# Tokenizer, neighbourhood attention, routed experts, decayed attention and soft experts

A Trainium2 kernel in raw Bass, and a series of changes to it. Each change is traced through the code, then its result is given.

The kernel runs a chain of blocks in which each engine has its own instruction stream, and every cross-engine order within a block is a semaphore wait. Most semaphores start with 16 credits from `give_credits`, so `done(n)`, which is n + 17, means that stage n has finished, and waits for negative n pass at once. `unrolled` issues an engine's stages step by step, where a stage with lead L handles item n + L in step n. In `layer_norm`, for 16 rows of [128, 512], the tensor engine's `centre` fills one of three `cen` banks, the vector engine's `move` copies it into `s.z`, and the scalar engine's `squares` fills one of eight `sq` buffers. For each group of four rows, `variance` fills `var`, `deviations` turns it into `rstd`, `spread` broadcasts that into four `wide` banks, and `normalise` scales the rows of `s.z` in place.

## The inputs

The reference program's inputs, by name, type and shape:

~~~text
x: int32 [32, 512]
L0_tok_freq_bands: float32 [32]
L0_tok_w1: float32 [64, 128]
L0_tok_b1: float32 [128]
L0_tok_gamma: float32 [128]
L0_tok_beta: float32 [128]
L0_tok_w2: float32 [128, 64]
L0_tok_b2: float32 [64]
L0_attn_w_qkv: float32 [64, 192]
L0_attn_b_qkv: float32 [192]
L0_attn_w_proj: float32 [64, 64]
L0_attn_b_proj: float32 [64]
L0_ffn_router_w: float32 [8, 64]
L0_ffn_w1: float32 [8, 64, 64]
L0_ffn_b1: float32 [8, 64]
L0_ffn_w2: float32 [8, 64, 64]
L0_ffn_b2: float32 [8, 64]
L1_attn_Wqkv: float32 [64, 192]
L1_attn_bqkv: float32 [192]
L1_ffn_Wr: float32 [64, 8]
L1_ffn_br: float32 [8]
L1_ffn_W1: float32 [8, 64, 64]
L1_ffn_b1: float32 [8, 64]
L1_ffn_g1: float32 [8, 64]
L1_ffn_be1: float32 [8, 64]
L1_ffn_m1: float32 [8, 64]
L1_ffn_v1: float32 [8, 64]
L1_ffn_W2: float32 [8, 64, 64]
L1_ffn_b2: float32 [8, 64]
L1_ffn_g2: float32 [8, 64]
L1_ffn_be2: float32 [8, 64]
L1_ffn_m2: float32 [8, 64]
L1_ffn_v2: float32 [8, 64]
L1_ffn_Wo: float32 [8, 64, 64]
L1_ffn_bo: float32 [8, 64]
~~~

## The kernel

This version passes the check below. Parts that the changes do not touch are left out, as marked.

~~~python
from contextlib import ExitStack
import numpy as np
import concourse.bass as bass
from concourse import mybir
F32 = mybir.dt.float32
F32R = mybir.dt.float32r
BF16 = mybir.dt.bfloat16
I32 = mybir.dt.int32
ALU = mybir.AluOpType
ACT = mybir.ActivationFunctionType
AX = mybir.AxisListType.X
NB, T, D = 32, 512, 64
NP = NB // 2
HID = 2 * D
NF = D // 2
NE = 8
EP = NE // 2
NH, DH = 8, 8
HL = NH // 2
ROUTES = 32
KW, DIL = 31, 2
TG = T // DIL
QT = 32
NT = TG // QT
WIN = 64
LN_EPS = 1e-5
BN_EPS = 1e-3
NEG = -1.0e30
ALPHA = 0.99
def window_start(t):
    return min(max(t * QT - KW // 2, 0), TG - WIN)
CONST_PARTS = [("ident", 128), ("dft", 4 * 2 * NF), ("shift", T), ("center", 128), ("mean64", 32), ("select", 128), ("mean128", 128),
               ("decay", 128), ("chunk_q", 128), ("chunk_k", 1), ("winmask", 4 * WIN), ("headmask", HL), ("vmask", 18), ("rank", NE),
               ("pick", EP * 128), ("moe_b2", 2)]
CONST_AT = {}
# ... lines 36 to 39 left out
CONST_COLS = _at
FIRST_CONST = CONST_AT["center"][0]
def constants():
# ... lines 43 to 47 left out
    c["select"] = np.tile(np.kron(np.eye(32, 2), np.ones((1, D))), (4, 1))
# ... lines 49 to 65 left out
    c["winmask"] = np.tile(mask.transpose(1, 0, 2).reshape(QT, -1), (4, 1))
# ... lines 67 to 82 left out
def allocate(nc, ctx):
    s = Buffers()
    def sb(name, shape, dt=F32):
        return ctx.enter_context(nc.sbuf_tensor(name, shape, dt))
# ... lines 87 to 127 left out
    s.loaded = ctx.enter_context(nc.semaphore("loaded"))
    s.bn_ready = ctx.enter_context(nc.semaphore("bn_ready"))
# ... lines 130 to 133 left out
COLS = {n: i for i, n in enumerate([
    "gamma", "beta", "tok_b2", "a0_bq", "a0_bk", "a0_bv", "a0_bp", "a1_bq", "a1_bk", "freq"])}
PAIRED = ["moe_b1", "f1_b2", "f1_g2", "f1_be2", "f1_m2", "f1_v2"]
SINGLE = ["f1_b1", "f1_g1", "f1_be1", "f1_m1", "f1_v1"]
WIDTH = {_n: EP for _n in PAIRED} | {_n: NE for _n in SINGLE}
COL_COUNT = 12
# ... lines 140 to 142 left out
def const(s, name, rows=128):
    at, n = CONST_AT[name]
    return s.const[0:rows, at:at + n]
# ... lines 146 to 188 left out
def prepare(nc, s, a):
    with ExitStack() as ctx:
        def sb(name, shape, dt=F32):
            return ctx.enter_context(nc.sbuf_tensor(name, shape, dt))
        def sem(name):
            return ctx.enter_context(nc.semaphore(name))
# ... lines 195 to 207 left out
        ps = [ctx.enter_context(nc.psum_tensor(f"prep_ps{n}", [128, 512], F32)) for n in range(5)]
# ... lines 209 to 213 left out
        SIGNAL, SIGNAL_T, POWER, SINCOS, MAG_T = 1, 11, 17, 22, 24
# ... lines 215 to 221 left out
        def _(pool):
            for t in cleared:
                nc.gpsimd.memset(t[:], 0.0).then_inc(zeroed, 1)
            pool.wait_ge(zeroed, len(cleared))
        @block.sync
        def _(sp):
            sp.dma_start(x_in[:], a["x"]).then_inc(x_loaded, 16)
            for dst, src in w1_loads[:-1]:
                sp.dma_start(dst, src).then_inc(w1_loaded, 16)
            sp.wait_ge(other_loaded, 16 * len(others))
        @block.scalar
        def _(sc):
            sc.dma_start(s.const[:, 0:FIRST_CONST], a["const"][:, 0:FIRST_CONST]).then_inc(const_loaded, 16)
            sc.wait_ge(zeroed, 1)
            for dst, src in w1_loads[-1:]:
                sc.dma_start(dst, src, allow_slow_non_contiguous=True).then_inc(w1_loaded, 16)
            for dst, src in others:
                sc.dma_start(dst, src, allow_slow_non_contiguous=True).then_inc(other_loaded, 16)
            sc.preload_act_table_set("sqrt_and_others")
            sc.wait_ge(dve, POWER)
            nc.scalar.activation(mag[:], power[:], ACT.Sqrt).then_inc(act, 1)
# ... lines 243 to 346 left out
BN_DIAG = 13
CREDITS = 16
def done(n):
    return n + (1 + CREDITS)
def give_credits(eng, *semaphores):
    for sem in semaphores:
        eng.sem_inc(sem, CREDITS)
def row(t, n):
    return t[:, bass.ds(n, 1), :].rearrange("p a b -> p (a b)")
class Step:
    def __init__(self, turn, offset, unroll):
        self.turn, self.offset, self.unroll = turn, offset, unroll
        self.n = turn * unroll + offset
        self.k = offset % unroll
    def of(self, size):
        return self.turn * (self.unroll // size) + self.offset // size
def staggered(eng, count, unroll, *stages):
# ... lines 364 to 374 left out
    for k in range(last * unroll):
        for lead, stage in stages:
            if k + lead < last * unroll:
                stage(Step(turns, k + lead, unroll))
def unrolled(count, unroll, *stages):
    most = max(lead for lead, _ in stages)
    for n in range(-most, count):
        for lead, stage in stages:
            if 0 <= n + lead < count:
                stage(Step((n + lead) // unroll, (n + lead) % unroll, unroll))
# ... lines 385 to 387 left out
def spectral_norm(nc, s, a):
    with ExitStack() as ctx:
        def sb(name, shape, dt=F32):
            return [ctx.enter_context(nc.sbuf_tensor(f"sn_{name}{k}", shape, dt)) for k in range(4)]
        def ps(name):
            return [ctx.enter_context(nc.psum_tensor(f"sn_{name}{k}", [128, T], F32)) for k in range(4)]
        def sem(name):
            return ctx.enter_context(nc.semaphore("sn_" + name))
# ... lines 396 to 402 left out
        def _(pool):
            give_credits(pool, s_wh)
            def weights(at):
                n, k = at.n, at.k
                phase = s.phase[:, bass.ds(n, 1)]
                pool.wait_ge(s_wl, done(n - 4))
                pool.wait_ge(s_hid, done(n - 4))
                nc.gpsimd.tensor_tensor(wh[k][:], s.w1s[:], phase.broadcast_to([128, HID]), ALU.mult).then_inc(s_wh, 1)
            staggered(nc.gpsimd, NB, 4, (0, weights))
            pool.wait_ge(s.loaded, 16 * len(loads))
            nc.gpsimd.tensor_scalar(s.bn_var[:, 0:NE], cols_of(s, "f1_v1"), BN_EPS, None, ALU.add).then_inc(s.bn_ready, 1)
            nc.gpsimd.tensor_scalar(s.bn_var[:, NE:NE + EP], cols_of(s, "f1_v2"), BN_EPS, None, ALU.add).then_inc(s.bn_ready, 1)
        @block.sync
        def _(sp):
            for dst, src in loads:
                sp.dma_start(dst, src, allow_slow_non_contiguous=True).then_inc(s.loaded, 16)
        @block.tensor
        def _(te):
            give_credits(te, s_hid, s_var)
            def hidden(at):
                n, k = at.n, at.k
                te.wait_ge(s_wl, done(n))
                te.wait_ge(s_z, done(n - 4))
                nc.tensor.matmul(hid[k][:], wh[k][:], s.shift[:], start=True, stop=False)
                nc.tensor.matmul(hid[k][:], wl[k][:], s.shift[:], start=False, stop=True).then_inc(s_hid, 1)
            def variance(at):
                n, k = at.n, at.k
                te.wait_ge(s_sq, done(n))
                te.wait_ge(s_ln, done(n - 4))
                nc.tensor.matmul(var[k][:], const(s, "mean128"), sq[k][:], start=True, stop=True).then_inc(s_var, 1)
            staggered(nc.tensor, NB, 4, (2, variance), (4, hidden))
        @block.scalar
        def _(sc):
            sc.preload_act_table_set("natural_log_exp_and_others")
            give_credits(sc, s_sq, s_ln, s_rstd)
            def squares(at):
                n, k = at.n, at.k
                sc.wait_ge(s_hid, done(n))
                sc.wait_ge(s_var, done(n - 4))
                nc.scalar.activation(sq[k][:], hid[k][:], ACT.Square, bias=s.tok_bias[:, bass.ds(n, 1)]).then_inc(s_sq, 1)
            def logarithm(at):
                n, k = at.n, at.k
# ... lines 445 to 447 left out
            def root(at):
# ... lines 449 to 451 left out
                nc.scalar.activation(rstd[k][:], ln[k][:], ACT.Exp, scale=-0.5).then_inc(s_rstd, 1)
            staggered(nc.scalar, NB, 4, (0, root), (1, logarithm), (3, squares))
            sc.wait_ge(s.bn_ready, 2)
            nc.scalar.activation(s.bn_scale, s.bn_var, ACT.Ln).then_inc(s.bn_ready, 1)
# ... lines 456 to 458 left out
        def _(ve):
            give_credits(ve, s_z, s_wl)
            def low(at):
                n, k = at.n, at.k
                ve.wait_ge(s_wh, done(n))
                ve.wait_ge(s_hid, done(n - 4))
                nc.vector.scalar_tensor_tensor(out=wl[k][:], in0=s.w1s[:], scalar=s.phase[:, bass.ds(n, 1)], in1=wh[k][:].bitcast(F32),
                                               op0=ALU.mult, op1=ALU.subtract).then_inc(s_wl, 1)
            def normalise(at):
                n, k = at.n, at.k
                ve.wait_ge(s_rstd, done(n))
                nc.vector.scalar_tensor_tensor(out=row(s.z, n), in0=hid[k][:], scalar=s.tok_bias[:, bass.ds(n, 1)],
                                               in1=rstd[k][:], op0=ALU.add, op1=ALU.mult).then_inc(s_z, 1)
            staggered(nc.vector, NB, 4, (4, low), (0, normalise))
def tokenizer_output(nc, s):
    with ExitStack() as ctx:
        g = [ctx.enter_context(nc.sbuf_tensor(f"to_g{k}", [128, 2, T], F32)) for k in range(4)]
        y = [ctx.enter_context(nc.psum_tensor(f"to_y{k}", [128, T], F32)) for k in range(4)]
        p_scale, p_bias = [ctx.enter_context(nc.psum_tensor("to_" + x, [128, 512], F32)) for x in ("scale", "bias")]
        s_g, s_y, s_h, s_derived, s_last, s_scaled = [ctx.enter_context(nc.semaphore("to_" + x)) for x in ("g", "y", "h", "derived", "last", "scaled")]
        block = ctx.enter_context(nc.Block())
        @block.scalar
        def _(sc):
            give_credits(sc, s_g)
            def gelu(at):
                sc.wait_ge(s_y, done(at.n - 4))
                nc.scalar.activation(g[at.k][:], s.z[:, bass.ds(at.n * 2, 2), :], ACT.Gelu, scale=col(s, "gamma"),
                                     bias=col(s, "beta")).then_inc(s_g, 1)
            staggered(nc.scalar, NP, 4, (0, gelu))
        @block.gpsimd
        def _(pool):
            n = [0]
            def step(ins):
                ins.then_inc(s_derived, 1)
                n[0] += 1
                pool.wait_ge(s_derived, n[0])
            derive_weights(nc, s, step)
        @block.tensor
        def _(te):
            give_credits(te, s_y)
            def product(at):
                te.wait_ge(s_g, done(at.n))
                te.wait_ge(s_h, done(at.n - 4))
                nc.tensor.matmul(y[at.k][0:64, :], s.tok_w2[:], g[at.k][:, 0, :], start=True, stop=True)
                nc.tensor.matmul(y[at.k][64:128, :], s.tok_w2[:], g[at.k][:, 1, :], start=True, stop=True).then_inc(s_y, 1)
            staggered(nc.tensor, NP, 4, (0, product))
            nc.tensor.matmul(p_bias[:, 0:1], s.a0_wp[:], col(s, "a0_bv"), start=True, stop=True).then_inc(s_last, 1)
            te.wait_ge(s_derived, BN_DIAG)
            nc.tensor.matmul(p_scale[:], const(s, "mean128"), s.feat[:], start=True, stop=True).then_inc(s_last, 1)
        @block.vector
        def _(ve):
            give_credits(ve, s_h)
            def bias(at):
                ve.wait_ge(s_y, done(at.n))
                nc.vector.tensor_scalar(row(s.h, at.n), y[at.k][:], col(s, "tok_b2"), None, ALU.add).then_inc(s_h, 1)
            staggered(nc.vector, NP, 4, (0, bias))
            ve.wait_ge(s_last, 1)
            nc.vector.tensor_tensor(col(s, "a0_bp"), p_bias[:, 0:1], col(s, "a0_bp"), ALU.add)
            ve.wait_ge(s_last, 2)
            w2 = s.f1_w2[:].rearrange("p a b -> p (a b)")
            nc.vector.scalar_tensor_tensor(out=w2, in0=p_scale[:], scalar=float(HID), in1=w2, op0=ALU.mult, op1=ALU.mult)
            nc.vector.memset(s.feat[:], 0.0).then_inc(s_scaled, 1)
            ve.wait_ge(s_scaled, 1)
def window_buffers(nc, ctx):
    return [ctx.enter_context(nc.sbuf_tensor(f"na_v{k}", [128, 2 * NT, 2, HL, 18], F32)) for k in range(2)]
def layer_norm(nc, s, tag, features=False, windows=None):
    with ExitStack() as ctx:
        def sb(name, n):
            return [ctx.enter_context(nc.sbuf_tensor(f"{tag}_{name}{k}", [128, T], F32)) for k in range(n)]
        def ps(name, n):
            return [ctx.enter_context(nc.psum_tensor(f"{tag}_{name}{k}", [128, T], F32)) for k in range(n)]
        sq, rstd = sb("sq", 8), sb("rstd", 2)
        cen, var, wide = ps("cen", 3), ps("var", 1)[0], ps("wide", 4)
        s_cen, s_sq, s_moved, s_var, s_ln, s_rstd, s_wide, s_z, s_feat = [ctx.enter_context(nc.semaphore(f"{tag}_s_{x}"))
                                                                         for x in ("cen", "sq", "moved", "var", "ln", "rstd", "wide", "z", "feat")]
        block = ctx.enter_context(nc.Block())
        @block.tensor
        def _(te):
            give_credits(te, s_cen, s_var, s_wide)
            def centre(at):
                te.wait_ge(s_moved, done(at.n - 3))
                nc.tensor.matmul(cen[at.n % 3][:], const(s, "center"), row(s.h, at.n), start=True, stop=True).then_inc(s_cen, 1)
            def variance(at):
                if at.k == 3:
                    te.wait_ge(s_sq, done(at.n))
                    te.wait_ge(s_ln, done(at.of(4) - 1))
                    for j in range(4):
                        mm = nc.tensor.matmul(var[32 * j:32 * j + 32, :], const(s, "mean64"), sq[(at.n - 3 + j) % 8][:], start=True, stop=True,
                                              skip_group_check=True)
                    mm.then_inc(s_var, 1)
            def spread(at):
                if at.k == 3:
                    q = at.of(4)
                    te.wait_ge(s_rstd, done(q))
                    te.wait_ge(s_z, done(4 * q - 1))
                    for j in range(4):
                        r = slice(32 * j, 32 * j + 32)
                        mm = nc.tensor.matmul(wide[j][:], const(s, "select")[r, :], rstd[q % 2][r, :], start=True, stop=True, skip_group_check=True)
                    mm.then_inc(s_wide, 1)
            unrolled(NP, 4, (9, centre), (4, variance), (3, spread))
        @block.scalar
        def _(sc):
            sc.preload_act_table_set("natural_log_exp_and_others")
            give_credits(sc, s_sq, s_ln, s_rstd)
            def squares(at):
                sc.wait_ge(s_moved, done(at.n))
                sc.wait_ge(s_var, done((at.n - 8) // 4))
                nc.scalar.activation(sq[at.n % 8][:], row(s.z, at.n), ACT.Square).then_inc(s_sq, 1)
            def deviations(at):
                if at.k == 3:
                    q = at.of(4)
                    sc.wait_ge(s_var, done(q))
                    sc.wait_ge(s_wide, done(q - 2))
                    nc.scalar.activation(rstd[q % 2][:], var[:], ACT.Ln, bias=s.eps[:]).then_inc(s_ln, 1)
                    sc.wait_ge(s_ln, done(q))
                    nc.scalar.activation(rstd[q % 2][:], rstd[q % 2][:], ACT.Exp, scale=-0.5).then_inc(s_rstd, 1)
            unrolled(NP, 4, (7, squares), (4, deviations))
        @block.vector
        def _(ve):
            give_credits(ve, s_moved, s_z)
            def move(at):
                ve.wait_ge(s_cen, done(at.n))
                nc.vector.tensor_copy(row(s.z, at.n), cen[at.n % 3][:]).then_inc(s_moved, 1)
            def normalise(at):
                ve.wait_ge(s_wide, done(at.of(4)))
                ve.wait_ge(s_sq, done(at.n))
                nc.vector.tensor_tensor(row(s.z, at.n), wide[at.k][:], row(s.z, at.n), ALU.mult).then_inc(s_z, 1)
            unrolled(NP, 4, (8, move), (0, normalise))
        @block.gpsimd
        def _(pool):
            if windows:
                for t in windows:
                    nc.gpsimd.memset(t[:], 0.0).then_inc(s_feat, 1)
                pool.wait_ge(s_feat, 2)
                for t in windows:
                    sums = t[:, :, :, :, 16:18].rearrange("p a b c d -> p (a b c) d")
                    nc.gpsimd.tensor_tensor(sums, sums, const(s, "vmask")[:, 16:18].unsqueeze(1).broadcast_to([128, 2 * NT * NH, 2]), ALU.add)\
                        .then_inc(s_feat, 1)
                pool.wait_ge(s_feat, 4)
            if features:
                give_credits(pool, s_feat)
                def add(at):
                    pool.wait_ge(s_z, done(at.n))
                    pool.wait_ge(s_feat, done(at.n - 1))
                    nc.gpsimd.tensor_tensor(s.feat[:], s.feat[:], row(s.z, at.n), ALU.add).then_inc(s_feat, 1)
                staggered(nc.gpsimd, NP, 4, (0, add))
def neighbourhood_attention(nc, s, v):
    with ExitStack() as ctx:
        def sb(name, shape, dt=F32, n=2):
            return [ctx.enter_context(nc.sbuf_tensor(f"na_{name}{k}", shape, dt)) for k in range(n)]
        def ps(name, shape, n=1):
            return [ctx.enter_context(nc.psum_tensor(f"na_{name}{k}", shape, F32)) for k in range(n)]
        def sem(name):
            return ctx.enter_context(nc.semaphore("na_" + name))
        TURNS = 2 * NP
        GROUPS = 2 * 2 * HL
        kblk = [s.z[:, NP + HL * k:NP + HL * k + HL, :].rearrange("p h (two t) -> p h two t", two=2) for k in range(2)]
        q, kk = sb("q", [128, 2, TG]), sb("k", [128, 2, TG])
        e, et, rowmax = sb("e", [128, GROUPS, WIN]), sb("et", [128, GROUPS // 2, 128]), sb("rowmax", [128, GROUPS])
        rden = sb("rden", [128, GROUPS, 2], n=1)[0]
        on, ot = sb("on", [128, 2, 2, 2, D]), sb("ot", [128, 2, TG])
        p_s = ps("ps", [128, 2, 2, HL * WIN], 2)
        p_t, p_o, p_m = ps("pt", [128, GROUPS // 2, 128])[0], ps("po", [128, 512])[0], ps("pm", [128, 512])[0]
        s_q, s_qd, s_k, s_kd, s_blk, s_v, s_vd, s_score, s_max, s_diff, s_e, s_et, s_etd, s_o, s_rden, s_on, s_ot, s_otd, s_out, s_h = [
# ... lines 623 to 625 left out
        def _(pool):
            give_credits(pool, s_blk)
            def keys_by_head(at):
                if at.k == 0:
                    j = at.of(2)
                    pool.wait_ge(s_kd, done(j))
                    pool.wait_ge(s_score, done(2 * j - 3))
                    for h in range(HL):
                        ins = nc.gpsimd.tensor_tensor(kblk[j % 2][:, h, :, :], kk[j % 2][:],
                                                      const(s, "headmask")[:, h:h + 1].unsqueeze(2).broadcast_to([128, 2, TG]), ALU.mult)
                    ins.then_inc(s_blk, 1)
            unrolled(TURNS, 2, (0, keys_by_head))
        @block.tensor
        def _(te):
            give_credits(te, s_q, s_k, s_v, s_score, s_et, s_o, s_ot, s_out)
            def keys(at):
                if at.k == 0:
                    j = at.of(2)
                    te.wait_ge(s_vd, done(2 * j - 2))
                    te.wait_ge(s_otd, done(j - 3))
                    nc.tensor.matmul(p_m[:], s.a0_wqk[:, 1, :], row(s.z, j), start=True, stop=True).then_inc(s_k, 1)
            def queries(at):
                if at.k == 1:
                    j = at.of(2)
                    te.wait_ge(s_kd, done(j))
                    te.wait_ge(s_h, done(j - 3))
                    nc.tensor.matmul(p_m[:], s.a0_wqk[:, 0, :], row(s.z, j), start=True, stop=True).then_inc(s_q, 1)
            def even_values(at):
                if at.k == 0:
# ... lines 655 to 658 left out
            def window_values(at):
                j, par = at.of(2), at.k
                te.wait_ge(s_vd, done(at.n - 1))
                if par == 0:
                    te.wait_ge(s_qd, done(j))
                    te.wait_ge(s_otd, done(j - 2))
                else:
                    te.wait_ge(s_qd, done(min(j + 1, NP - 1)))
                    te.wait_ge(s_h, done(j - 2))
                by_head = s.a0_wv[:].rearrange("p (x c d) -> p c x d", c=2, d=DH)
                for t in range(NT):
                    first = par + DIL * window_start(t)
                    window = row(s.z, j)[:, first:first + DIL * (WIN - 1) + 1:DIL]
                    for c in range(2):
                        mm = nc.tensor.matmul(p_m[WIN * c:WIN * c + WIN, 64 * t:64 * t + 64], window, by_head[:, c],
                                              start=True, stop=True, skip_group_check=True)
                mm.then_inc(s_v, 1)
            def turn(at):
                if at.k == 1:
                    j = at.of(2)
# ... lines 679 to 681 left out
                    for par in range(2):
                        for half in range(2):
                            mm = nc.tensor.transpose(p_m[:, par * TG + half * 128:par * TG + half * 128 + 128],
                                                     on[j % 2][:, par, half, :, :].rearrange("p b d -> p (b d)"), const(s, "ident"))
                    mm.then_inc(s_ot, 1)
            def project(at):
                if at.k == 1:
                    j = at.of(2)
                    te.wait_ge(s_otd, done(j))
                    te.wait_ge(s_kd, done(min(j + 3, NP - 1)))
                    te.wait_ge(s_vd, done(min(2 * j + 4, TURNS - 1)))
                    nc.tensor.matmul(p_m[:], s.a0_wp[:], ot[j % 2][:].rearrange("p a b -> p (a b)"), start=True, stop=True).then_inc(s_out, 1)
            def scores(at):
                j, par = at.of(2), at.k
                te.wait_ge(s_diff, done(2 * at.n - 1))
                if par == 0:
                    te.wait_ge(s_qd, done(j))
                    te.wait_ge(s_blk, done(j))
                tiles = [(half, c, b, f) for half in range(2) for c in range(4) for b in range(2) for f in range(2)]
                for _, c, b, f in tiles[:16]:
                    r = slice(32 * (2 * b + f), 32 * (2 * b + f) + 32)
                    kind = (0, 1, 1, 2)[c]
                    nc.tensor.matmul(p_s[b][QT * c:QT * c + QT, f, :, :], s.ident_b[r, r], s.winmask[r, kind:kind + 2, :, :],
                                     start=True, stop=False, skip_group_check=True)
                for half, c, b, f in tiles:
                    r = slice(32 * (2 * b + f), 32 * (2 * b + f) + 32)
                    t = 4 * half + c
                    w = window_start(t)
                    mm = nc.tensor.matmul(p_s[b][QT * c:QT * c + QT, f, half, :], q[j % 2][r, par, t * QT:t * QT + QT],
                                          kblk[j % 2][r, :, par, w:w + WIN], start=False, stop=True, skip_group_check=True)
                mm.then_inc(s_score, 1)
            def transposes(b):
                def stage(at):
                    te.wait_ge(s_e, done(2 * at.n + b))
                    te.wait_ge(s_etd, done(2 * at.n + b - 1))
                    for c in range(GROUPS // 2):
                        mm = nc.tensor.transpose(p_t[:, c, :], e[b][:, 2 * c:2 * c + 2, :].rearrange("p h w -> p (h w)"), const(s, "ident"))
                    mm.then_inc(s_et, 1)
                return stage
            def values(b):
                def stage(at):
                    j, par = at.of(2), at.k
                    te.wait_ge(s_etd, done(2 * at.n + b))
                    te.wait_ge(s_on, done(at.n - 1))
                    if b == 0:
                        te.wait_ge(s_vd, done(at.n))
                    for f in range(2):
                        for half in range(2):
                            for c2 in range(2):
                                hp = 2 * f + c2
                                at_col = ((half * 2 + b) * HL + hp) * 18
                                for t in range(4):
                                    mm = nc.tensor.matmul(p_o[QT * t:QT * t + QT, at_col:at_col + 18],
                                                          et[b][:, (f * 2 + half) * 2 + c2, QT * t:QT * t + QT],
                                                          v[j % 2][:, par * NT + 4 * half + t, b, hp, :], start=True, stop=True, skip_group_check=True)
                    mm.then_inc(s_o, 1)
                return stage
            unrolled(TURNS, 2, (3, scores), (3, even_values), (5, queries),
                     (2, transposes(1)), (2, values(0)), (5, keys), (3, odd_values),
                     (2, values(1)), (3, transposes(0)), (0, project), (1, turn))
        @block.scalar
        def _(sc):
            sc.preload_act_table_set("natural_log_exp_and_others")
            give_credits(sc, s_qd, s_kd, s_vd, s_e, s_etd, s_otd)
            def fetch_queries(at):
                if at.k == 1:
                    j = at.of(2)
                    sc.wait_ge(s_q, done(j))
                    sc.wait_ge(s_score, done(2 * j - 3))
                    nc.scalar.activation(q[j % 2][:], p_m[:].rearrange("p (t two) -> p two t", two=2), ACT.Identity, bias=col(s, "a0_bq")).then_inc(s_qd, 1)
            def fetch_keys(at):
                if at.k == 0:
                    j = at.of(2)
                    sc.wait_ge(s_k, done(j))
                    sc.wait_ge(s_blk, done(j - 2))
                    nc.scalar.activation(kk[j % 2][:], p_m[:].rearrange("p (t two) -> p two t", two=2), ACT.Identity, bias=col(s, "a0_bk")).then_inc(s_kd, 1)
            def fetch_even_values(at):
                if at.k == 0:
# ... lines 760 to 763 left out
            def fetch_values(at):
# ... lines 765 to 767 left out
                for c in range(2):
                    hf = slice(WIN * c, WIN * c + WIN)
                    out = v[j % 2][hf, par * NT:par * NT + NT, :, :, DH * c:DH * c + DH]
                    ins = nc.scalar.activation(out.rearrange("p t b h d -> p (t b h) d"), p_m[hf, :].rearrange("p (x d) -> p x d", d=DH), ACT.Copy)
                ins.then_inc(s_vd, 1)
# ... lines 773 to 783 left out
            def fetch_output(at):
                if at.k == 1:
# ... lines 786 to 788 left out
                    nc.scalar.activation(ot[j % 2][:].rearrange("p a b -> p (a b)"), p_m[:], ACT.Copy).then_inc(s_otd, 1)
            unrolled(TURNS, 2, (3, fetch_even_values), (5, fetch_queries), (2, fetch(1)), (3, exponential(0)),
                     (5, fetch_keys), (3, fetch_odd_values), (3, exponential(1)), (3, fetch(0)), (1, fetch_output))
        @block.vector
        def _(ve):
            give_credits(ve, s_max, s_diff, s_rden, s_on, s_h)
            def maximum(b):
                def stage(at):
                    ve.wait_ge(s_score, done(at.n))
                    scored = p_s[b][:].rearrange("p f a (h w) -> p (f a h) w", w=WIN)
                    nc.vector.tensor_reduce(rowmax[b][:], scored, AX, ALU.max).then_inc(s_max, 1)
                    ve.wait_ge(s_max, done(2 * at.n + b))
                    ve.wait_ge(s_et, done(2 * (at.n - 1) + b))
                    nc.vector.tensor_tensor(e[b][:], scored, rowmax[b][:].unsqueeze(2).broadcast_to([128, GROUPS, WIN]), ALU.subtract).then_inc(s_diff, 1)
                return stage
            def normalise(at):
                j, par = at.of(2), at.k
                ve.wait_ge(s_o, done(2 * at.n + 1))
                o = p_o[:, 0:GROUPS * 18].rearrange("p (g d) -> p g d", d=18)
                nc.vector.reciprocal(rden[:], o[:, :, 16:18]).then_inc(s_rden, 1)
                ve.wait_ge(s_rden, done(at.n))
                ve.wait_ge(s_ot, done(j - 2))
                nc.vector.tensor_tensor(on[j % 2][:, par].rearrange("p a b (h c d) -> p (a b h) c d", c=2, d=DH),
                                        o[:, :, 0:16].rearrange("p g (c d) -> p g c d", c=2),
                                        rden[:].unsqueeze(3).broadcast_to([128, GROUPS, 2, DH]), ALU.mult).then_inc(s_on, 1)
            def residual(at):
                if at.k == 1:
                    j = at.of(2)
                    ve.wait_ge(s_out, done(j))
                    h = row(s.h, j).rearrange("p (t two) -> p two t", two=2)
                    nc.vector.scalar_tensor_tensor(out=h, in0=p_m[:].rearrange("p (two t) -> p two t", two=2), scalar=col(s, "a0_bp"),
                                                   in1=h, op0=ALU.add, op1=ALU.add).then_inc(s_h, 1)
            unrolled(TURNS, 2, (3, maximum(0)), (3, maximum(1)), (2, normalise), (0, residual))
def mixture_of_experts(nc, s):
    with ExitStack() as ctx:
        def sb(name, shape, dt=F32, n=2):
            return [ctx.enter_context(nc.sbuf_tensor(f"me_{name}{k}", shape, dt)) for k in range(n)]
        def ps(name, shape, n=1):
            return [ctx.enter_context(nc.psum_tensor(f"me_{name}{k}", shape, F32)) for k in range(n)]
        PAIRS = 4
# ... lines 829 to 831 left out
        high, first_of, second_of, top, gap, w_best, w_next = [
            sb(x, [128, groups] + ([NE] if x == "high" else []), F32R if x == "high" else F32, n=1)[0]
            for x in ("high", "first", "second", "top", "gap", "wbest", "wnext")]
        ct_in = sb("ctin", [128, 4, PAIRS, 2, ROUTES], n=1)[0]
# ... lines 836 to 838 left out
        s_rl, s_lt, s_rt, s_route, s_gap, s_tanh, s_ctin = [ctx.enter_context(nc.semaphore("me_" + x)) for x in (
            "rl", "lt", "rt", "route", "gap", "tanh", "s_ctin")]
        LINKS = 20
        s_zero, s_hz, s_t, s_ct, s_w1, s_c, s_g, s_gw, s_w2, s_h = [
            ctx.enter_context(nc.semaphore("me_" + x)) for x in ("zero", "hz", "t", "ct", "w1", "c", "g", "gw", "w2", "h")]
# ... lines 844 to 848 left out
        def _(pool):
            nc.gpsimd.memset(ct_in[:], 0.0).then_inc(s_zero, 1)
            give_credits(pool, s_hz)
            def tokens(at):
                nc.gpsimd.tensor_tensor(row(s.h, at.n), row(s.h, at.n), row(s.z, at.n), ALU.add).then_inc(s_hz, 1)
            unrolled(NP, 2, (0, tokens))
        @block.tensor
        def _(te):
            give_credits(te, s_t, s_w1, s_c, s_w2, s_rl, s_rt)
            def logits_of(at):
# ... lines 859 to 864 left out
                if at.k == 1:
# ... lines 866 to 868 left out
                    mm.then_inc(s_rt, 1)
            def turn(at):
                if at.k % 8 == 0:
                    two, part = at.of(8), at.k // 8
# ... lines 873 to 878 left out
            def first(at):
# ... lines 880 to 885 left out
                mm.then_inc(s_w1, 1)
            def spread(at):
                slot, ep = where(at)
                routes = ct[at.of(8) % 2]
# ... lines 890 to 931 left out
        def _(ve):
# ... lines 933 to 1005 left out
            def residual(at):
                slot, ep = where(at)
                if ep == EP - 1:
                    i = at.of(4)
                    ve.wait_ge(s_w2, done(at.n))
                    ve.wait_ge(s_hz, done(i))
                    nc.vector.tensor_tensor(row(s.h, i), p_y[slot][:], row(s.h, i), ALU.add).then_inc(s_h, 1)
            unrolled(EP * NP, 16, (1, weigh), (0, residual), (18, router))
CHUNK = 128
CHUNKS = T // CHUNK
def decayed_attention(nc, s):
    with ExitStack() as ctx:
        def sb(name, shape, n=2):
            return [ctx.enter_context(nc.sbuf_tensor(f"da_{name}{k}", shape, F32)) for k in range(n)]
        def ps(name, shape):
            return ctx.enter_context(nc.psum_tensor("da_" + name, shape, F32))
# ... lines 1022 to 1027 left out
        s_zero, s_qk, s_qkd, s_v, s_vd, s_qd, s_s, s_sm, s_w, s_st, s_state, s_y, s_h, *s_zin = [
            ctx.enter_context(nc.semaphore("da_" + x)) for x in ("zero", "qk", "qkd", "v", "vd", "s_qd", "s", "s_sm", "w", "st", "state", "y", "h", "zin0", "zin1")]
# ... lines 1030 to 1034 left out
        def _(sp):
            def fetch(at):
                k, z = at.k, row(s.z, at.n)
                sp.wait_ge(s_qk, done(at.n - 2))
                for x in range(2):
                    sp.dma_start(swapped[k][half[x], :], z[half[1 - x], :]).then_inc(s_zin[k], 16)
            unrolled(NP, 2, (0, fetch))
        @block.gpsimd
        def _(pool):
            nc.gpsimd.memset(state[:], 0.0).then_inc(s_zero, 1)
            give_credits(pool, s_qd)
            def decayed_queries(at):
                pool.wait_ge(s_qkd, done(at.n))
                pool.wait_ge(s_y, done(at.n - 2))
                nc.gpsimd.tensor_tensor(qd[at.k][:].rearrange("p (c n) -> p c n", c=CHUNKS - 1),
                                        q[at.k][:, CHUNK:].rearrange("p (c n) -> p c n", c=CHUNKS - 1),
                                        const(s, "chunk_q").unsqueeze(1).broadcast_to([128, CHUNKS - 1, CHUNK]), ALU.mult).then_inc(s_qd, 1)
            unrolled(NP, 2, (0, decayed_queries))
        @block.tensor
        def _(te):
            give_credits(te, s_qk, s_v, s_s, s_w, s_y)
            def project(at):
                k = at.k
                te.wait_ge(s_zin[k], at.of(2) * 32 + 32)
# ... lines 1059 to 1098 left out
        def _(sc):
            give_credits(sc, s_qkd)
            def fetch(at):
                k = at.k
                sc.wait_ge(s_qk, done(at.n))
                sc.wait_ge(s_s, done(at.n - 2))
                sc.wait_ge(s_qd, done(at.n - 2))
                nc.scalar.activation(q[k][:], p_qk[:, 0, :], ACT.Identity, bias=col(s, "a1_bq"))
                nc.scalar.activation(kk[k][:], p_qk[:, 1, :], ACT.Identity, bias=col(s, "a1_bk")).then_inc(s_qkd, 1)
            unrolled(NP, 2, (0, fetch))
        @block.vector
        def _(ve):
            give_credits(ve, s_vd, s_sm, s_st, s_h)
            ve.sem_inc(s_state, 2 * CREDITS)
            def values(at):
                k = at.k
                ve.wait_ge(s_v, done(at.n))
                ve.wait_ge(s_y, done(at.n - 2))
                fetched = p_v[:].rearrange("p b (c m d) -> p m (b c) d", c=CHUNKS, m=2)
                bias = [s.a1_bvk[:, m, :].unsqueeze(1).broadcast_to([128, 2 * CHUNKS, D]) for m in range(2)]
                nc.vector.tensor_tensor(v[k][:].rearrange("p b c d -> p (b c) d"), fetched[:, 0], bias[0], ALU.add)
                nc.vector.scalar_tensor_tensor(out=kd[k][:].rearrange("p b c d -> p (b c) d"), in0=fetched[:, 1], scalar=const(s, "chunk_k"), in1=bias[1],
                                               op0=ALU.mult, op1=ALU.add).then_inc(s_vd, 1)
# ... lines 1122 to 1127 left out
            def states(at):
# ... lines 1129 to 1133 left out
                for j in range(1, CHUNKS - 1):
                    ve.wait_ge(s_state, 2 * at.n + (2 * CREDITS + j))
                    for b in range(2):
                        ins = nc.vector.scalar_tensor_tensor(out=state[half[b], j, half[b]], in0=state[half[b], j - 1, half[b]], scalar=float(np.float32(ALPHA)) ** CHUNK,
                                                             in1=p_w[half[b], D * j:D * j + D], op0=ALU.mult, op1=ALU.add)
                    ins.then_inc(s_state if j < CHUNKS - 2 else s_st, 1)
            def residual(at):
                ve.wait_ge(s_y, done(at.n))
                nc.vector.tensor_tensor(row(s.h, at.n), p_y[:], row(s.h, at.n), ALU.add).then_inc(s_h, 1)
            ve.wait_ge(s_zero, 1)
            unrolled(NP, 2, (0, decay), (0, states), (1, values), (0, residual))
def soft_router(nc, s):
    with ExitStack() as ctx:
        def sb(name, shape):
            return ctx.enter_context(nc.sbuf_tensor("sr_" + name, shape, F32))
# ... lines 1149 to 1151 left out
        ps = [ctx.enter_context(nc.psum_tensor(f"sr_p{k}", [128, 4, 128], F32)) for k in range(6)]
        s_p, s_v, s_a = [ctx.enter_context(nc.semaphore("sr_" + x)) for x in ("pe", "dve", "act")]
        block = ctx.enter_context(nc.Block())
        @block.tensor
        def _(te):
            for c in range(4):
                nc.tensor.matmul(ps[0][:, c, :], s.feat[:, c * 128:c * 128 + 128], s.f1_wr[:], start=True, stop=True).then_inc(s_p, 1)
            te.wait_ge(s_v, 8)
            for ep in range(EP):
                for c in range(4):
                    nc.tensor.matmul(ps[1 + ep][:, c, :], wide_w[:, c, 2 * ep:2 * ep + 2, :].rearrange("p a b -> p (a b)"), const(s, "ident"),
                                     start=True, stop=True).then_inc(s_p, 1)
            for ep in range(EP):
                te.wait_ge(s_a, ep + 2)
                nc.tensor.matmul(ps[5][:].rearrange("p a b -> p (a b)"), s.f1_wdup[:, ep, :, :].rearrange("p a b -> p (a b)"), s.f1_w[:, ep, :],
                                 start=(ep == 0), stop=(ep == EP - 1)).then_inc(s_p, 1)
        @block.scalar
        def _(sc):
            sc.preload_act_table_set("natural_log_exp_and_others")
            sc.wait_ge(s_v, 4)
            nc.scalar.activation(w[:], logits[:], ACT.Exp).then_inc(s_a, 1)
            for ep in range(EP):
                sc.wait_ge(s_p, 4 + 4 * (ep + 1))
                nc.scalar.activation(s.f1_w[:, ep, :], ps[1 + ep][:].rearrange("p a b -> p (a b)"), ACT.Copy).then_inc(s_a, 1)
            sc.wait_ge(s_p, 24)
            nc.scalar.activation(s.f1_r, ps[5][:].rearrange("p a b -> p (a b)"), ACT.Copy).then_inc(s_a, 1)
# ... lines 1178 to 1197 left out
def soft_experts(nc, s, out):
    with ExitStack() as ctx:
        def sb(name, shape, n=2):
            return [ctx.enter_context(nc.sbuf_tensor(f"se_{name}{k}", shape, F32)) for k in range(n)]
        def ps(name, shape, n=1):
            return [ctx.enter_context(nc.psum_tensor(f"se_{name}{k}", shape, F32)) for k in range(n)]
# ... lines 1204 to 1207 left out
        s_hr, s_w1, s_a1, s_w2, s_a2, s_wo, s_res, s_t, s_rows, *s_zin = [
            ctx.enter_context(nc.semaphore("se_" + x)) for x in ("hr", "w1", "s_a1", "w2", "s_a2", "wo", "s_res", "t", "s_rows", "zin0", "zin1")]
        s_out = [ctx.enter_context(nc.semaphore(f"se_out{k}")) for k in range(2)]
# ... lines 1211 to 1215 left out
        def _(pool):
            give_credits(pool, s_hr)
            def shift(at):
                nc.gpsimd.tensor_tensor(row(s.h, at.n), row(s.h, at.n), s.f1_r, ALU.add).then_inc(s_hr, 1)
            unrolled(NP, 2, (0, shift))
        @block.tensor
        def _(te):
# ... lines 1223 to 1243 left out
            def third(at):
# ... lines 1245 to 1251 left out
                mm.then_inc(s_wo, 1)
            def turn(at):
                slot, ep = where(at)
                if ep == EP - 1:
# ... lines 1256 to 1282 left out
        def _(ve):
# ... lines 1284 to 1291 left out
            def residual(at):
                slot, ep = where(at)
                if ep == EP - 1:
# ... lines 1295 to 1297 left out
                    ve.wait_ge(s_t, done(i - 2))
                    nc.vector.tensor_tensor(res[slot][:], p_y[:], row(s.h, i), ALU.add).then_inc(s_res, 1)
            unrolled(EP * NP, 8, (1, weigh), (0, residual))
        @block.sync
        def _(sp):
            for x in s_out:
                sp.sem_inc(x, 16)
            def fetch(at):
                k, z = at.k, row(s.z, at.n)
                sp.wait_ge(s_w1, done(EP * at.n - (EP + 1)))
                for x in range(2):
                    sp.dma_start(swapped[k][half[x], :], z[half[1 - x], :]).then_inc(s_zin[k], 16)
            def store(at):
                sp.wait_ge(s_rows, done(at.n))
                sp.dma_start(out[bass.ds(at.n * 2, 2), :, :].rearrange("b (p t) c -> p b (t c)", t=4),
                             rows[at.k][:].rearrange("p b t c -> p b (t c)")).then_inc(s_out[at.k], 16)
            unrolled(NP, 2, (2, fetch), (0, store))
            for x in s_out:
                sp.wait_ge(x, 16 * (1 + NP // 2))
def build(nc, a, out):
    with ExitStack() as ctx:
# ... lines 1319 to 1333 left out
_INS = ['x', 'L0_tok_freq_bands', 'L0_tok_w1', 'L0_tok_b1', 'L0_tok_gamma', 'L0_tok_beta', 'L0_tok_w2', 'L0_tok_b2',
# ... lines 1335 to 1338 left out
def kernel(**inputs):
# ... lines 1340 to 1343 left out
    for name in _INS + ["const"]:
        array = constants() if name == "const" else np.ascontiguousarray(inputs[name])
        arrays[f"in_{name}"] = array
        aps[name] = nc.dram_tensor(f"in_{name}", array.shape, mybir.dt.from_np(array.dtype), kind="ExternalInput").ap()
    out = nc.dram_tensor("out", (NB, T, D), F32, kind="ExternalOutput").ap()
# ... lines 1349 to 1352 left out
~~~

## The check

Each version is built for the chip and then run in the instruction-level simulator with its race detector on. The run must end, and the outputs must be finite and agree with the reference within bounds. A version can fail by a data race (a PSUM bank conflict among them), a semaphore race, a deadlock, NaN or inf, wrong values, a read of memory that it has not written, or a refusal by the build. The simulator fills memory that was never written with NaN and refuses most reads of bytes that still belong to an earlier tile.

## Change 1, to the kernel above

~~~diff
--- before.py
+++ after.py
@@ -536,6 +536,7 @@
         def _(te):
             give_credits(te, s_cen, s_var, s_wide)
             def centre(at):
+                te.wait_ge(s_sq, done(at.n - 3))
                 te.wait_ge(s_moved, done(at.n - 3))
                 nc.tensor.matmul(cen[at.n % 3][:], const(s, "center"), row(s.h, at.n), start=True, stop=True).then_inc(s_cen, 1)
             def variance(at):
@@ -555,15 +556,15 @@
                         r = slice(32 * j, 32 * j + 32)
                         mm = nc.tensor.matmul(wide[j][:], const(s, "select")[r, :], rstd[q % 2][r, :], start=True, stop=True, skip_group_check=True)
                     mm.then_inc(s_wide, 1)
-            unrolled(NP, 4, (9, centre), (4, variance), (3, spread))
+            unrolled(NP, 4, (7, centre), (4, variance), (0, spread))
         @block.scalar
         def _(sc):
             sc.preload_act_table_set("natural_log_exp_and_others")
             give_credits(sc, s_sq, s_ln, s_rstd)
             def squares(at):
-                sc.wait_ge(s_moved, done(at.n))
+                sc.wait_ge(s_cen, done(at.n))
                 sc.wait_ge(s_var, done((at.n - 8) // 4))
-                nc.scalar.activation(sq[at.n % 8][:], row(s.z, at.n), ACT.Square).then_inc(s_sq, 1)
+                nc.scalar.activation(sq[at.n % 8][:], cen[at.n % 3][:], ACT.Square).then_inc(s_sq, 1)
             def deviations(at):
                 if at.k == 3:
                     q = at.of(4)
@@ -572,7 +573,7 @@
                     nc.scalar.activation(rstd[q % 2][:], var[:], ACT.Ln, bias=s.eps[:]).then_inc(s_ln, 1)
                     sc.wait_ge(s_ln, done(q))
                     nc.scalar.activation(rstd[q % 2][:], rstd[q % 2][:], ACT.Exp, scale=-0.5).then_inc(s_rstd, 1)
-            unrolled(NP, 4, (7, squares), (4, deviations))
+            unrolled(NP, 4, (5, squares), (2, deviations))
         @block.vector
         def _(ve):
             give_credits(ve, s_moved, s_z)
@@ -581,9 +582,9 @@
                 nc.vector.tensor_copy(row(s.z, at.n), cen[at.n % 3][:]).then_inc(s_moved, 1)
             def normalise(at):
                 ve.wait_ge(s_wide, done(at.of(4)))
-                ve.wait_ge(s_sq, done(at.n))
+                ve.wait_ge(s_moved, done(at.n))
                 nc.vector.tensor_tensor(row(s.z, at.n), wide[at.k][:], row(s.z, at.n), ALU.mult).then_inc(s_z, 1)
-            unrolled(NP, 4, (8, move), (0, normalise))
+            unrolled(NP, 4, (6, move), (0, normalise))
         @block.gpsimd
         def _(pool):
             if windows:
~~~

In `layer_norm`, `squares` now reads `cen` instead of `s.z`, `centre` also waits on `s_sq`, `normalise` waits on `s_moved`, and the stage leads on three engines change. Two things are to be checked: whether each `cen` buffer keeps its values until both `squares` and `move` have read it, and whether `move` reaches every `s_moved` count `centre` needs before `spread` without `normalise` first needing that `s_wide`.

Each `cen` buffer holds 512 fp32 per partition, 2048 bytes, one PSUM bank. `centre` of row n awaits both `s_sq` and `s_moved` at `done(at.n - 3)`, so the tensor engine cannot overwrite a buffer before both readers finish. Between the two readers stands no wait. `move` awaits `s_cen` at `done(at.n)`; `squares` awaits the same count and `s_var` at `done((at.n - 8) // 4)`, which is 15 for row 0 and covered by the 16 credits. Once `centre` of row 0 completes, both engines may read `cen[0]` over all 128 partitions together. The Trainium skill's PSUM page counts a ScalarE read beside a VectorE read in one bank and quadrant as a collision.

The second place breaks too, but later. The vector engine issues `move` of rows 0 to 6, then `normalise` of row 0 blocks on `s_wide`. That count comes from `spread` of group 0, queued behind `centre` of row 10, which awaits `s_moved` of row 7, queued behind that `normalise`. The unordered reads of row 0 come first, so the data race decides.

Verdict: it fails with a data race.

Result: the version failed with a data race.

~~~text
PsumBankConflict: PSUM bank conflict (core 0): Activation READ(ln0_cen0) and the earlier DVE READ(ln0_cen0) both use PSUM bank 0, partitions 0-31, and nothing orders them: the earlier instruction is DVE instruction #110 and engine Activation is only synchronized with DVE instructions through #109. Two engines may not access one 2048-byte PSUM bank within the same 32-partition quadrant at the same time, reads included and whether or not their bytes overlap (here partitions 0-127 on DVE and 0-127 on Activation): the bank is one single-ported RAM per partition and the hardware does not arbitrate. On trn2 the NEFF runs to completion and NRT reports TRAINIUM_NC_ERROR_TYPE_PSUM_COLLISION (NRT_EXEC_COMPLETED_WITH_ERR, code 1004), a colliding read can return corrupted data and a colliding Activation or DVE write is mostly dropped; measured for every pairing of a PE write, an Activation read or write and a DVE read or write in one block, clean across quadrants and across banks. Order the two with a semaphore wait, or put them on different banks. (neuron-cc's scheduler fences such pairs, in a pass concourse does not run; Tile serializes the accesses to each PSUM bank.)
[cut]
~~~

## Change 2, to the kernel above

~~~diff
--- before.py
+++ after.py
@@ -581,9 +581,9 @@
                 nc.vector.tensor_copy(row(s.z, at.n), cen[at.n % 3][:]).then_inc(s_moved, 1)
             def normalise(at):
                 ve.wait_ge(s_wide, done(at.of(4)))
-                ve.wait_ge(s_sq, done(at.n))
+                ve.wait_ge(s_moved, done(at.n))
                 nc.vector.tensor_tensor(row(s.z, at.n), wide[at.k][:], row(s.z, at.n), ALU.mult).then_inc(s_z, 1)
-            unrolled(NP, 4, (8, move), (0, normalise))
+            unrolled(NP, 4, (6, move), (0, normalise))
         @block.gpsimd
         def _(pool):
             if windows:
~~~

In `layer_norm`, `normalise` waits on `s_moved` instead of `s_sq`, and the lead of `move` over `normalise` drops from 8 to 6. Two things are to be checked: whether `squares` has finished reading a row of `s.z` before `normalise` overwrites it, and whether `move` supplies every `s_moved` count that `centre` and `squares` need before `normalise` blocks on `s_wide`.

`normalise` overwrites `row(s.z, at.n)` after `s_wide` of its group q. `spread` raises that count after awaiting `s_rstd` at `done(q)`; the Exp behind `s_rstd` follows `sc.wait_ge(s_var, done(q))`; and `variance` of group q awaits `s_sq` of row 4q + 3. All four `squares` of the group have therefore finished reading before `s_wide` rises. The new `s_moved` wait covers the row's own copy.

The vector engine issues `move` of rows 0 to 4q + 6 before `normalise` of row 4q blocks. `spread` of group q is issued in step 4q, behind `centre` of row 4q + 9, which awaits `s_moved` of row 4q + 6. `deviations` of group q stands behind `squares` of row 4q + 6, which awaits the same copy and `s_var` of group q - 1. That copy's `s_cen` comes from `centre` in step 4q - 3, ahead of this `spread`. `variance` of group q stands behind `centre` of row 4q + 8, which awaits row 4q + 5. For group 0, seven copies are needed and seven are issued. For a later group the `normalise` calls ahead of the copy of row 4q + 6 are of rows below 4q and need `s_wide` of group q - 1 at most, so every wait is met.

Verdict: it passes the check.

Result: the version passed the check.

## Change 3, on top of change 2

~~~diff
--- before.py
+++ after.py
@@ -572,7 +572,7 @@
                     nc.scalar.activation(rstd[q % 2][:], var[:], ACT.Ln, bias=s.eps[:]).then_inc(s_ln, 1)
                     sc.wait_ge(s_ln, done(q))
                     nc.scalar.activation(rstd[q % 2][:], rstd[q % 2][:], ACT.Exp, scale=-0.5).then_inc(s_rstd, 1)
-            unrolled(NP, 4, (7, squares), (4, deviations))
+            unrolled(NP, 4, (5, squares), (2, deviations))
         @block.vector
         def _(ve):
             give_credits(ve, s_moved, s_z)
@@ -581,7 +581,7 @@
                 nc.vector.tensor_copy(row(s.z, at.n), cen[at.n % 3][:]).then_inc(s_moved, 1)
             def normalise(at):
                 ve.wait_ge(s_wide, done(at.of(4)))
-                ve.wait_ge(s_moved, done(at.n))
+                ve.wait_ge(s_sq, done(at.n))
                 nc.vector.tensor_tensor(row(s.z, at.n), wide[at.k][:], row(s.z, at.n), ALU.mult).then_inc(s_z, 1)
             unrolled(NP, 4, (6, move), (0, normalise))
         @block.gpsimd
~~~

In `layer_norm`, the leads of `squares` and `deviations` each drop by 2, and `normalise` waits on `s_sq` again instead of `s_moved`. Two things are to be checked: whether the scalar engine's order of `squares` and `deviations` lets `s_rstd` reach each count `spread` awaits, and whether the `s_sq` wait orders `normalise` after both `move` and `squares` on the same row of `s.z`.

In scalar step n, `squares` of row n + 5 precedes `deviations` for n + 2. Group q's `deviations` therefore falls in step 4q + 1, behind `squares` of row 4q + 6. That square awaits `s_moved` of row 4q + 6, which the vector engine issues just before `normalise` of row 4q, and `s_var` of group q - 1. `centre` of row 4q + 6 is issued in tensor step 4q - 3, ahead of `spread` of group q in step 4q. `deviations` then awaits `s_var` of group q, raised in step 4q - 1, and `s_wide` of group q - 2. So `s_rstd` reaches `done(q)` without `spread` of group q. `centre` of row 4q + 9, just ahead of that `spread`, awaits the same copy of row 4q + 6.

`squares` of row n runs behind `sc.wait_ge(s_moved, done(at.n))` and raises `s_sq` when it completes. `s_sq` at `done(n)` therefore means that `move` has written the row and `squares` has read it. `variance` of the group already awaited `s_sq` of row 4q + 3, so this wait can always pass after `s_wide`.

Verdict: it passes the check.

Result: the version passed the check.

## Change 4, on top of change 3

~~~diff
--- before.py
+++ after.py
@@ -583,7 +583,7 @@
                 ve.wait_ge(s_wide, done(at.of(4)))
                 ve.wait_ge(s_sq, done(at.n))
                 nc.vector.tensor_tensor(row(s.z, at.n), wide[at.k][:], row(s.z, at.n), ALU.mult).then_inc(s_z, 1)
-            unrolled(NP, 4, (6, move), (0, normalise))
+            unrolled(NP, 4, (8, move), (0, normalise))
         @block.gpsimd
         def _(pool):
             if windows:
~~~

In `layer_norm`, the lead of `move` over `normalise` on the vector engine goes from 6 to 8. Two things are to be checked: whether `centre` can raise `s_cen` for each row that `move` awaits before `normalise` of the row eight earlier has run, and whether the waits of `squares` and `deviations`, at leads 5 and 2, can all be met under that order.

On the vector engine `move` of row n + 8 now stands directly ahead of `normalise` of row n. Its `s_cen` comes from `centre` in tensor step n - 1, which awaits `s_moved` of row n + 5, a copy issued three steps earlier. Any `spread` queued ahead belongs to a group q with 4q ≤ n - 2. It awaits `s_z` of row 4q - 1, at most n - 3, and an `s_rstd` behind `squares` of row 4q + 6, at most n + 4. Any `variance` ahead needs `squares` of rows up to n + 2. None of these needs `normalise` of row n.

`deviations` of group q stands behind `squares` of row 4q + 6. That row's `move` is in vector step 4q - 2, behind `normalise` of row 4q - 3, which needs `s_wide` of group q - 1 and the `s_sq` count of its own row, which that `s_wide` implies. `squares` of that row also awaits `s_var` of group q - 1. `deviations` itself awaits `s_wide` of group q - 2 and `s_var` of group q, whose `variance` stands behind `centre` of row 4q + 8, awaiting the copy of row 4q + 5. Each of these chains needs `spread` of no group later than q - 1, so all waits are met.

Verdict: it passes the check.

Result: the version passed the check.

## Change 5, to the kernel above

~~~diff
--- before.py
+++ after.py
@@ -555,7 +555,7 @@
                         r = slice(32 * j, 32 * j + 32)
                         mm = nc.tensor.matmul(wide[j][:], const(s, "select")[r, :], rstd[q % 2][r, :], start=True, stop=True, skip_group_check=True)
                     mm.then_inc(s_wide, 1)
-            unrolled(NP, 4, (9, centre), (4, variance), (3, spread))
+            unrolled(NP, 4, (7, centre), (4, variance), (0, spread))
         @block.scalar
         def _(sc):
             sc.preload_act_table_set("natural_log_exp_and_others")
~~~

In `layer_norm`, the tensor engine's lead of `centre` goes from 9 to 7 and that of `spread` from 3 to 0. Two things are to be checked: whether the `s_sq` and `s_ln` counts that `variance` awaits can be reached before `spread` of the preceding group, and whether `move` can supply the `s_moved` counts `centre` awaits while `normalise` is held on `s_wide`.

In tensor step 4q + 3 the order is now `centre` of row 4q + 10, `variance` of group q + 1, then `spread` of group q. That `variance` awaits `s_sq` of row 4q + 7 and `s_ln` of group q. On the scalar queue `deviations` of group q follows `squares` of row 4q + 6 and precedes `squares` of row 4q + 7. It awaits `s_var` of group q, raised in tensor step 4q - 1, and `s_wide` of group q - 2, raised in step 4q - 5. `squares` of row 4q + 7 awaits its copy and `s_var` of group q - 1. Both counts are reached with `spread` of group q still queued, and the `s_ln` wait keeps the single `var` bank until Ln has read it.

`move` leads `normalise` by 8, so rows 0 to 4q + 8 are copied before `normalise` of row 4q blocks on `s_wide`. `centre` of row 4q + 10 awaits `s_moved` of row 4q + 7. For group 0 that is eight copies needed and nine issued. The ninth takes `s_cen` from `centre` of row 8 in step 1, which awaits row 5. `spread` is reached.

Verdict: it passes the check.

Result: the version passed the check.
